# Scratch memset ahead of the causal clearing on the Pool engine in the attention phase

A Trainium2 kernel in raw Bass, reviewed for correctness before it was run.

## The reference

~~~python
import numpy as np
import jax
import jax.numpy as jnp
def _softmax(x, axis=-1):
    return jax.nn.softmax(x, axis=axis)
def _gelu(x):
    return jax.nn.gelu(x, approximate=True)
def _silu(x):
    return jax.nn.silu(x)
def _sigmoid(x):
    return jax.nn.sigmoid(x)
def _layernorm(x, axis=-1, eps=1e-05):
    m = jnp.mean(x, axis=axis, keepdims=True)
    v = jnp.var(x, axis=axis, keepdims=True)
    return (x - m) / jnp.sqrt(v + eps)
def _scatter_add(tgt, idx, src, axis=0):
    return tgt.at[idx].add(src)
def _segment_sum(src, seg, n):
    return jax.ops.segment_sum(src, seg, n)
kernel_name = 'mk_lm_tower_d1_tok_ids512_r4_5c5a82'
def setup_inputs(seed: int=0):
    np.random.seed(seed)
    _w = jnp.asarray
    def _rec_inputs():
        import jax
        import jax.numpy as jnp
        _rk = jax.random.key(seed)
        x = jax.random.randint(jax.random.fold_in(_rk, 1), (16, 512), 0, 12564, jnp.int32)
        return x
    x = _rec_inputs()
    def _L0_tok_setup():
        import jax, jax.numpy as jnp
        import numpy as np
        VOCAB = 50257
        PROJ_DIM = 128
        B, S = (8, 1024)
        key = jax.random.key(seed)
        kx, kw = jax.random.split(key)
        x = jax.random.randint(kx, (B, S), 0, VOCAB)
        W = jax.random.normal(kw, (PROJ_DIM, VOCAB), dtype=jnp.float32) * 0.02
        return {'x': x, 'W': W}
    _L0_tok_all = _L0_tok_setup()
    _L0_tok_in = {k: v for k, v in _L0_tok_all.items() if k in ('W',)}
    del _L0_tok_all
    def _L0_attn_setup():
        import jax, jax.numpy as jnp
        import numpy as np
        SQRT_DK = np.sqrt(512.0).astype(np.float32)
        key = jax.random.key(seed)
        k1, k2, k3 = jax.random.split(key, 3)
        x = jax.random.normal(k1, (16, 512, 128), dtype=jnp.float32)
        W1 = jax.random.normal(k2, (128, 10), dtype=jnp.float32) * 0.05
        W2 = jax.random.normal(k3, (10, 128), dtype=jnp.float32) * 0.05
        return {'x': x, 'W1': W1, 'W2': W2}
    _L0_attn_all = _L0_attn_setup()
    _L0_attn_in = {k: v for k, v in _L0_attn_all.items() if k in ('W1', 'W2')}
    del _L0_attn_all
    def _L0_ffn_setup():
        import jax, jax.numpy as jnp
        import numpy as np
        D = 128
        H = 8
        K = 4
        HD = D // H
        def _ln(x, w, b, eps=1e-05):
            m = x.mean(-1, keepdims=True)
            v = ((x - m) ** 2).mean(-1, keepdims=True)
            return (x - m) / jnp.sqrt(v + eps) * w + b
        def _spatial_experts(xn, idx, in_w, in_b, out_w, out_b):
            W = in_w[idx]
            qkv = jnp.einsum('btd,bed->bte', xn, W) + in_b[idx][:, None, :]
            q, k, v = jnp.split(qkv, 3, axis=-1)
            B, T, _ = xn.shape
            q = q.reshape(B, T, H, HD) * HD ** (-0.5)
            k = k.reshape(B, T, H, HD)
            v = v.reshape(B, T, H, HD)
            att = jax.nn.softmax(jnp.einsum('bthd,bshd->bhts', q, k), axis=-1)
            o = jnp.einsum('bhts,bshd->bthd', att, v).reshape(B, T, D)
            return jnp.einsum('btd,bod->bto', o, out_w[idx]) + out_b[idx][:, None, :]
        def _temporal_experts(xt, idx, qw, qb, kw, kb, vw, vb, pw, pb):
            B, T, _ = xt.shape
            q = (jnp.einsum('btd,bod->bto', xt, qw[idx]) + qb[idx][:, None, :]).reshape(B, T, H, HD)
            k = (jnp.einsum('btd,bod->bto', xt, kw[idx]) + kb[idx][:, None, :]).reshape(B, T, H, HD)
            v = (jnp.einsum('btd,bod->bto', xt, vw[idx]) + vb[idx][:, None, :]).reshape(B, T, H, HD)
            logits = jnp.einsum('bthd,bshd->bhts', q, k) * HD ** (-0.5)
            causal = jnp.tril(jnp.ones((T, T), dtype=bool))
            logits = jnp.where(causal, logits, -jnp.inf)
            att = jax.nn.softmax(logits, axis=-1)
            o = jnp.einsum('bhts,bshd->bthd', att, v).reshape(B, T, D)
            o = jnp.einsum('btd,bod->bto', o, pw[idx]) + pb[idx][:, None, :]
            return xt + o
        def _cross_mha(q_in, kv_in, in_w, in_b, out_w, out_b):
            B, T, _ = q_in.shape
            S = kv_in.shape[1]
            Wq, Wk, Wv = (in_w[:D], in_w[D:2 * D], in_w[2 * D:])
            bq, bk, bv = (in_b[:D], in_b[D:2 * D], in_b[2 * D:])
            q = (q_in @ Wq.T + bq).reshape(B, T, H, HD) * HD ** (-0.5)
            k = (kv_in @ Wk.T + bk).reshape(B, S, H, HD)
            v = (kv_in @ Wv.T + bv).reshape(B, S, H, HD)
            att = jax.nn.softmax(jnp.einsum('bthd,bshd->bhts', q, k), axis=-1)
            o = jnp.einsum('bhts,bshd->bthd', att, v).reshape(B, T, D)
            return o @ out_w.T + out_b
        key = jax.random.key(seed)
        ks = iter(jax.random.split(key, 40))
        B, T = (64, 64)
        p = lambda *shape: jax.random.normal(next(ks), shape, dtype=jnp.float32) * 0.02
        inp = {'x': jax.random.normal(next(ks), (B, T, D), dtype=jnp.float32), 'router_w1': p(128, D), 'router_b1': jnp.zeros((128,), jnp.float32), 'router_w2': p(2 * K, 128), 'router_b2': jnp.zeros((2 * K,), jnp.float32), 'norm_s_w': jnp.ones((D,), jnp.float32), 'norm_s_b': jnp.zeros((D,), jnp.float32), 'norm_t_w': jnp.ones((D,), jnp.float32), 'norm_t_b': jnp.zeros((D,), jnp.float32), 'sp_in_w': p(K, 3 * D, D), 'sp_in_b': jnp.zeros((K, 3 * D), jnp.float32), 'sp_out_w': p(K, D, D), 'sp_out_b': jnp.zeros((K, D), jnp.float32), 'tq_w': p(K, D, D), 'tq_b': jnp.zeros((K, D), jnp.float32), 'tk_w': p(K, D, D), 'tk_b': jnp.zeros((K, D), jnp.float32), 'tv_w': p(K, D, D), 'tv_b': jnp.zeros((K, D), jnp.float32), 'tp_w': p(K, D, D), 'tp_b': jnp.zeros((K, D), jnp.float32), 'cross_in_w': p(3 * D, D), 'cross_in_b': jnp.zeros((3 * D,), jnp.float32), 'cross_out_w': p(D, D), 'cross_out_b': jnp.zeros((D,), jnp.float32), 'norm_mlp_w': jnp.ones((D,), jnp.float32), 'norm_mlp_b': jnp.zeros((D,), jnp.float32), 'mlp_w1': p(4 * D, D), 'mlp_b1': jnp.zeros((4 * D,), jnp.float32), 'mlp_w2': p(D, 4 * D), 'mlp_b2': jnp.zeros((D,), jnp.float32)}
        return inp
    _L0_ffn_all = _L0_ffn_setup()
    _L0_ffn_in = {k: v for k, v in _L0_ffn_all.items() if k in ('router_w1', 'router_b1', 'router_w2', 'router_b2', 'norm_s_w', 'norm_s_b', 'norm_t_w', 'norm_t_b', 'sp_in_w', 'sp_in_b', 'sp_out_w', 'sp_out_b', 'tq_w', 'tq_b', 'tk_w', 'tk_b', 'tv_w', 'tv_b', 'tp_w', 'tp_b', 'cross_in_w', 'cross_in_b', 'cross_out_w', 'cross_out_b', 'norm_mlp_w', 'norm_mlp_b', 'mlp_w1', 'mlp_b1', 'mlp_w2', 'mlp_b2')}
    del _L0_ffn_all
    return {'x': x, 'L0_tok_W': _L0_tok_in['W'], 'L0_attn_W1': _L0_attn_in['W1'], 'L0_attn_W2': _L0_attn_in['W2'], 'L0_ffn_router_w1': _L0_ffn_in['router_w1'], 'L0_ffn_router_b1': _L0_ffn_in['router_b1'], 'L0_ffn_router_w2': _L0_ffn_in['router_w2'], 'L0_ffn_router_b2': _L0_ffn_in['router_b2'], 'L0_ffn_norm_s_w': _L0_ffn_in['norm_s_w'], 'L0_ffn_norm_s_b': _L0_ffn_in['norm_s_b'], 'L0_ffn_norm_t_w': _L0_ffn_in['norm_t_w'], 'L0_ffn_norm_t_b': _L0_ffn_in['norm_t_b'], 'L0_ffn_sp_in_w': _L0_ffn_in['sp_in_w'], 'L0_ffn_sp_in_b': _L0_ffn_in['sp_in_b'], 'L0_ffn_sp_out_w': _L0_ffn_in['sp_out_w'], 'L0_ffn_sp_out_b': _L0_ffn_in['sp_out_b'], 'L0_ffn_tq_w': _L0_ffn_in['tq_w'], 'L0_ffn_tq_b': _L0_ffn_in['tq_b'], 'L0_ffn_tk_w': _L0_ffn_in['tk_w'], 'L0_ffn_tk_b': _L0_ffn_in['tk_b'], 'L0_ffn_tv_w': _L0_ffn_in['tv_w'], 'L0_ffn_tv_b': _L0_ffn_in['tv_b'], 'L0_ffn_tp_w': _L0_ffn_in['tp_w'], 'L0_ffn_tp_b': _L0_ffn_in['tp_b'], 'L0_ffn_cross_in_w': _L0_ffn_in['cross_in_w'], 'L0_ffn_cross_in_b': _L0_ffn_in['cross_in_b'], 'L0_ffn_cross_out_w': _L0_ffn_in['cross_out_w'], 'L0_ffn_cross_out_b': _L0_ffn_in['cross_out_b'], 'L0_ffn_norm_mlp_w': _L0_ffn_in['norm_mlp_w'], 'L0_ffn_norm_mlp_b': _L0_ffn_in['norm_mlp_b'], 'L0_ffn_mlp_w1': _L0_ffn_in['mlp_w1'], 'L0_ffn_mlp_b1': _L0_ffn_in['mlp_b1'], 'L0_ffn_mlp_w2': _L0_ffn_in['mlp_w2'], 'L0_ffn_mlp_b2': _L0_ffn_in['mlp_b2']}
def reference(x, L0_tok_W, L0_attn_W1, L0_attn_W2, L0_ffn_router_w1, L0_ffn_router_b1, L0_ffn_router_w2, L0_ffn_router_b2, L0_ffn_norm_s_w, L0_ffn_norm_s_b, L0_ffn_norm_t_w, L0_ffn_norm_t_b, L0_ffn_sp_in_w, L0_ffn_sp_in_b, L0_ffn_sp_out_w, L0_ffn_sp_out_b, L0_ffn_tq_w, L0_ffn_tq_b, L0_ffn_tk_w, L0_ffn_tk_b, L0_ffn_tv_w, L0_ffn_tv_b, L0_ffn_tp_w, L0_ffn_tp_b, L0_ffn_cross_in_w, L0_ffn_cross_in_b, L0_ffn_cross_out_w, L0_ffn_cross_out_b, L0_ffn_norm_mlp_w, L0_ffn_norm_mlp_b, L0_ffn_mlp_w1, L0_ffn_mlp_b1, L0_ffn_mlp_w2, L0_ffn_mlp_b2):
    import jax
    import jax.numpy as jnp
    def _L0_tok_ref(x, W):
        import jax, jax.numpy as jnp
        import numpy as np
        VOCAB = 50257
        PROJ_DIM = 128
        B, S = (8, 1024)
        return jnp.take(W.T, x, axis=0)
    def _L0_attn_ref(x, W1, W2):
        import jax, jax.numpy as jnp
        import numpy as np
        SQRT_DK = np.sqrt(512.0).astype(np.float32)
        B, A, D = x.shape
        left = jnp.einsum('bad,dr->bar', x, W1)
        right = jnp.einsum('rd,bcd->brc', W2, x)
        scores = jnp.einsum('bar,brc->bac', left, right)
        attn = jax.nn.softmax(scores / SQRT_DK, axis=-1)
        out = jnp.einsum('bac,bcd->bad', attn, x)
        return out
    def _L0_ffn_ref(x, router_w1, router_b1, router_w2, router_b2, norm_s_w, norm_s_b, norm_t_w, norm_t_b, sp_in_w, sp_in_b, sp_out_w, sp_out_b, tq_w, tq_b, tk_w, tk_b, tv_w, tv_b, tp_w, tp_b, cross_in_w, cross_in_b, cross_out_w, cross_out_b, norm_mlp_w, norm_mlp_b, mlp_w1, mlp_b1, mlp_w2, mlp_b2):
        import jax, jax.numpy as jnp
        import numpy as np
        D = 128
        H = 8
        K = 4
        HD = D // H
        def _ln(x, w, b, eps=1e-05):
            m = x.mean(-1, keepdims=True)
            v = ((x - m) ** 2).mean(-1, keepdims=True)
            return (x - m) / jnp.sqrt(v + eps) * w + b
        def _spatial_experts(xn, idx, in_w, in_b, out_w, out_b):
            W = in_w[idx]
            qkv = jnp.einsum('btd,bed->bte', xn, W) + in_b[idx][:, None, :]
            q, k, v = jnp.split(qkv, 3, axis=-1)
            B, T, _ = xn.shape
            q = q.reshape(B, T, H, HD) * HD ** (-0.5)
            k = k.reshape(B, T, H, HD)
            v = v.reshape(B, T, H, HD)
            att = jax.nn.softmax(jnp.einsum('bthd,bshd->bhts', q, k), axis=-1)
            o = jnp.einsum('bhts,bshd->bthd', att, v).reshape(B, T, D)
            return jnp.einsum('btd,bod->bto', o, out_w[idx]) + out_b[idx][:, None, :]
        def _temporal_experts(xt, idx, qw, qb, kw, kb, vw, vb, pw, pb):
            B, T, _ = xt.shape
            q = (jnp.einsum('btd,bod->bto', xt, qw[idx]) + qb[idx][:, None, :]).reshape(B, T, H, HD)
            k = (jnp.einsum('btd,bod->bto', xt, kw[idx]) + kb[idx][:, None, :]).reshape(B, T, H, HD)
            v = (jnp.einsum('btd,bod->bto', xt, vw[idx]) + vb[idx][:, None, :]).reshape(B, T, H, HD)
            logits = jnp.einsum('bthd,bshd->bhts', q, k) * HD ** (-0.5)
            causal = jnp.tril(jnp.ones((T, T), dtype=bool))
            logits = jnp.where(causal, logits, -jnp.inf)
            att = jax.nn.softmax(logits, axis=-1)
            o = jnp.einsum('bhts,bshd->bthd', att, v).reshape(B, T, D)
            o = jnp.einsum('btd,bod->bto', o, pw[idx]) + pb[idx][:, None, :]
            return xt + o
        def _cross_mha(q_in, kv_in, in_w, in_b, out_w, out_b):
            B, T, _ = q_in.shape
            S = kv_in.shape[1]
            Wq, Wk, Wv = (in_w[:D], in_w[D:2 * D], in_w[2 * D:])
            bq, bk, bv = (in_b[:D], in_b[D:2 * D], in_b[2 * D:])
            q = (q_in @ Wq.T + bq).reshape(B, T, H, HD) * HD ** (-0.5)
            k = (kv_in @ Wk.T + bk).reshape(B, S, H, HD)
            v = (kv_in @ Wv.T + bv).reshape(B, S, H, HD)
            att = jax.nn.softmax(jnp.einsum('bthd,bshd->bhts', q, k), axis=-1)
            o = jnp.einsum('bhts,bshd->bthd', att, v).reshape(B, T, D)
            return o @ out_w.T + out_b
        pooled = x.mean(axis=1)
        h = jax.nn.gelu(pooled @ router_w1.T + router_b1, approximate=False)
        route = jax.nn.softmax(h @ router_w2.T + router_b2, axis=-1)
        idx_s = jnp.argmax(route[:, :K], axis=-1)
        idx_t = jnp.argmax(route[:, K:], axis=-1)
        xn = _ln(x, norm_s_w, norm_s_b)
        spatial_out = _spatial_experts(xn, idx_s, sp_in_w, sp_in_b, sp_out_w, sp_out_b)
        xt = _ln(x, norm_t_w, norm_t_b)
        temporal_out = _temporal_experts(xt, idx_t, tq_w, tq_b, tk_w, tk_b, tv_w, tv_b, tp_w, tp_b)
        fused = _cross_mha(spatial_out, temporal_out, cross_in_w, cross_in_b, cross_out_w, cross_out_b)
        x = x + fused
        h2 = _ln(x, norm_mlp_w, norm_mlp_b)
        x = x + (jax.nn.gelu(h2 @ mlp_w1.T + mlp_b1, approximate=False) @ mlp_w2.T + mlp_b2)
        return x
    h = _L0_tok_ref(x, L0_tok_W)
    h = h + _L0_attn_ref(_layernorm(h, axis=-1), L0_attn_W1, L0_attn_W2)
    h = h + _L0_ffn_ref(_layernorm(h, axis=-1), L0_ffn_router_w1, L0_ffn_router_b1, L0_ffn_router_w2, L0_ffn_router_b2, L0_ffn_norm_s_w, L0_ffn_norm_s_b, L0_ffn_norm_t_w, L0_ffn_norm_t_b, L0_ffn_sp_in_w, L0_ffn_sp_in_b, L0_ffn_sp_out_w, L0_ffn_sp_out_b, L0_ffn_tq_w, L0_ffn_tq_b, L0_ffn_tk_w, L0_ffn_tk_b, L0_ffn_tv_w, L0_ffn_tv_b, L0_ffn_tp_w, L0_ffn_tp_b, L0_ffn_cross_in_w, L0_ffn_cross_in_b, L0_ffn_cross_out_w, L0_ffn_cross_out_b, L0_ffn_norm_mlp_w, L0_ffn_norm_mlp_b, L0_ffn_mlp_w1, L0_ffn_mlp_b1, L0_ffn_mlp_w2, L0_ffn_mlp_b2)
    return h
_drawn_inputs = setup_inputs
def setup_inputs(seed=0):
    import zlib
    import numpy as np
    out = dict(_drawn_inputs(seed))
    spreads = {'L0_ffn_router_b1': (0.0, 0.8),
     'L0_ffn_router_b2': (0.0, 2.0),
     'L0_ffn_norm_s_w': (1.0, 0.6),
     'L0_ffn_norm_s_b': (0.0, 2.0),
     'L0_ffn_norm_t_w': (1.0, 0.6),
     'L0_ffn_norm_t_b': (0.0, 0.8),
     'L0_ffn_sp_in_b': (0.0, 2.0),
     'L0_ffn_sp_out_b': (0.0, 2.0),
     'L0_ffn_tq_b': (0.0, 2.0),
     'L0_ffn_tk_b': (0.0, 2.0),
     'L0_ffn_tv_b': (0.0, 0.8),
     'L0_ffn_tp_b': (0.0, 0.8),
     'L0_ffn_cross_in_b': (0.0, 0.408),
     'L0_ffn_cross_out_b': (0.0, 0.1),
     'L0_ffn_norm_mlp_w': (1.0, 0.6),
     'L0_ffn_norm_mlp_b': (0.0, 0.8),
     'L0_ffn_mlp_b1': (0.0, 0.302),
     'L0_ffn_mlp_b2': (0.0, 0.1)}
    factors = {'L0_ffn_router_w1': 8.0,
     'L0_ffn_router_w2': 8.0,
     'L0_ffn_sp_in_w': 64.0,
     'L0_ffn_sp_out_w': 64.0,
     'L0_ffn_tq_w': 8.0,
     'L0_ffn_tk_w': 8.0,
     'L0_ffn_tv_w': 8.0,
     'L0_ffn_tp_w': 8.0}
    for name, (base, spread) in spreads.items():
        noise = np.random.default_rng([zlib.crc32(name.encode()), seed]).standard_normal(out[name].shape)
        drawn = base * np.exp(spread * noise) if base else spread * noise
        out[name] = jnp.asarray(drawn.astype(out[name].dtype))
    for name, factor in factors.items():
        out[name] = (out[name] * factor).astype(out[name].dtype)
    return out
~~~

## The kernel before

This version passed the check below.

Parts that the change does not touch are left out, as marked.

~~~python
from contextlib import ExitStack
import concourse.bass as bass
from concourse import mybir
ALU = mybir.AluOpType
ACT = mybir.ActivationFunctionType
AX_X = mybir.AxisListType.X
F32 = mybir.dt.float32
BF16 = mybir.dt.bfloat16
I32 = mybir.dt.int32
U32 = mybir.dt.uint32
P = 128
B, T = 16, 512
NB = T // P
H, HD = 8, 16
K = 4
F = 4 * P
NPART = 3
Q_PARTS = (0, 0, 0, 1, 1, 2)
K_PARTS = (0, 1, 2, 0, 1, 0)
NPROD = len(Q_PARTS)
RA = NPROD * HD
RB = RA + NPART
GQ = H // 4
EPS = 1e-5
SCALE = HD ** -0.5
SCALE_D = 512.0 ** -0.5
NEG = -1e30
EXP_AND_LN = 6
GELU_SET = 10
TURN_AT, NEGATE_AT = 1, 1
PROJECT_AT = (4, 7, 10)
HIGH_AT, MIDDLE_AT = (4, 7), (9, 12)
WEIGH_AT = 3
VALUES_AT = 10
GROUP_1_AT, GROUP_2_AT = 28, 12
SWAP_AT, RECIP_AT = 17, 20
OUTPUT_AT, KEEP_AT = 30, 31
LAG = 8
TILES = H * NB
RL, RC = 3, 3
W_Q, W_K, W_V, W_BQ, W_BK, W_BV = 0, P, 2 * P, 3 * P, 3 * P + 1, 3 * P + 2
IN_COLS = W_BV + P
O_W, O_B = 0, P
OUT_COLS = P + 1
DESK = (("mC", "qT", "kT", "vT", "oT"), ("mS", "qC", "kC", "vC", "oC"), ("mT", "qS", "kS", "vS", "oS"))
DESK_BATCH = {"mC": -2, "qT": 0, "kT": 0, "vT": 0, "oT": -1, "mS": 0, "qC": -1, "kC": -1, "vC": -1, "oC": -2,
              "mT": 0, "qS": 1, "kS": 1, "vS": 1, "oS": 0}
STEADY = (2, B - 1)
LAST = B + 2
# ... lines 50 to 56 left out
DESK_FIRST = desk_count(STEADY[0])
DESK_USES = sum(len(s) for s in DESK)
# ... lines 59 to 81 left out
def program(nc, x_ids, table, w12, router_w1, router_b1, router_w2, router_b2, norms, s_in, s_out, t_in, t_out,
            c_in, c_out, c_bias, mlp_w1, mlp_b1, mlp_w2, mlp_b2, out):
    out_v = out.rearrange("b (n p) d -> b p n d", p=P)
    with ExitStack() as ctx:
        ident = ctx.enter_context(nc.sbuf_tensor("ident", [P, P], F32))
        low = ctx.enter_context(nc.sbuf_tensor("low", [P, 1], F32))
        high = ctx.enter_context(nc.sbuf_tensor("high", [P, 1], F32))
        eps_t = ctx.enter_context(nc.sbuf_tensor("eps_t", [P, NB], F32))
        minus_half = ctx.enter_context(nc.sbuf_tensor("minus_half", [P, NB], F32))
        norm_cols = ctx.enter_context(nc.sbuf_tensor("norm_cols", [P, 6], F32))
        expert = ctx.enter_context(nc.sbuf_tensor("expert", [1, 2 * B], I32))
        X = ctx.enter_context(nc.sbuf_tensor("X", [P, B * NB, P + 2], F32))
        xhatT = ctx.enter_context(nc.sbuf_tensor("xhatT", [P, B, T], F32))
        psum = ctx.enter_context(nc.psum_tensor("psum", [P, 8, 512], F32))
        scrap = ctx.enter_context(nc.sbuf_tensor("scrap", [1, 1], F32))
# ... lines 97 to 116 left out
def embed_and_mix(nc, shared, x_ids, table, w12, router_w1, router_b1, router_w2, router_b2, norms, out_v):
    scrap, ident, low, high, eps_t, minus_half, norm_cols, expert, X, xhatT, psum = shared
    with ExitStack() as ctx:
        def sb(name, shape, dt=F32):
            return ctx.enter_context(nc.sbuf_tensor(name, shape, dt))
        def sem(name):
            return ctx.enter_context(nc.semaphore(name))
# ... lines 124 to 198 left out
        MAXIMA, LR, TURN, POOLED = 4, 5, 6, 7
        LOADS = 7
        HALF_AT = B
        LO_LAG, SCORE_LAG, MAX_LAG = 4, 6, 7
        with nc.Block() as block:
            @block.sync
            def _(sp):
# ... lines 206 to 237 left out
                sp.wait_ge(expert_in, 16)
            @block.gpsimd
            def _(pool):
                nc.gpsimd.memset(ident[:], 0.0)
                nc.gpsimd.memset(mean_col[:], 1.0 / T)
                nc.gpsimd.memset(eps_t[:], EPS)
                nc.gpsimd.memset(minus_half[:], -0.5)
                nc.gpsimd.iota(place[:], pattern=[[1, K]], base=-K, channel_multiplier=0,
                               allow_small_or_imprecise_dtypes=True).then_inc(consts, 1)
                pool.wait_ge(consts, 1)
                nc.gpsimd.affine_select(out=ident[:], in_=ident[:], compare_op=ALU.not_equal, fill=1.0, base=0,
                                        pattern=[[-1, P]], channel_multiplier=1).then_inc(consts, 1)
                pool.wait_ge(loaded, 16 * LOADS)
                def fetch(b):
                    if b >= 2:
                        pool.wait_ge(got[b % 2], 64 * (b // 2))
                    for n in range(NB):
                        nc.gpsimd.indirect_dma_start(
                            h[:, NB * b + n, :], None, table,
                            bass.IndirectOffsetOnAxis(ap=ids[:, NB * b + n:NB * b + n + 1].bitcast(U32), axis=0),
                        ).then_inc(got[b % 2], 16)
                def low_part(b):
                    pool.wait_ge(lr_mid, b + 1)
                    nc.gpsimd.tensor_tensor(parts[:, 2, b, :], rem[:, b, :], parts[:, 1, b, :], ALU.subtract)\
                        .then_inc(lr_lo, 1)
                for b in range(B + LO_LAG):
# ... lines 264 to 267 left out
                def root(stats, var, done, number, mv, vare, rstd, used=None):
                    pool.wait_ge(stats, number + 1)
                    at_least(pool, done, number)
                    nc.gpsimd.tensor_tensor(vare[:], mv[:, :, 1], eps_t[:], ALU.add).then_inc(var, 1)
                    pool.wait_ge(var, number + 1)
                    if used:
                        at_least(pool, used, number)
                    nc.gpsimd.tensor_tensor(rstd, vare[:], minus_half[:], ALU.pow).then_inc(done, 1)
                def roots(b, odd):
                    if exists(b):
# ... lines 278 to 441 left out
                        last = nc.scalar.activation(xh[:, n, :], xs[:, odd, n, :], ACT.Identity,
                                                    bias=shift3[:, n:n + 1], scale=rstd3_t[:, n:n + 1])
                    last.then_inc(xh_ready, 1)
                def soften_and_keep(b, odd):
                    if exists(b + 1):
                        soften(b + 1, 1 - odd)
                    if exists(b - 3):
                        keep(b - 3, 1 - odd)
                    if exists(b - 2):
                        again(b - 2, odd)
                soften(0, 0)
                halves_of_pairs(act, soften_and_keep, 2, B // 2 - 1, B // 2 + 2)
                act.wait_ge(r_pe, 1)
                nc.scalar.activation(rh[:], psum[:, 0, 0:B], ACT.Gelu, bias=rb1[:]).then_inc(r_act, 1)
                act.wait_ge(r_dve, 4)
                nc.scalar.activation(rex[:], rl[:], ACT.Exp, bias=rsc[:, 1:2], accum_out=rsc[:, 2:3]).then_inc(r_act, 1)
            @block.tensor
            def _(pe):
                pe.wait_ge(consts, 2)
                pe.wait_ge(loaded, 16 * LOADS)
                def turn_maxima(half):
                    pe.wait_ge(reduced, B * half + B)
                    at_least(pe, neg_step, 5 * half)
                    nc.tensor.transpose(psum[0:B * NB // 2, MAXIMA, 0:P],
                                        mx[:, B * NB // 2 * half:B * NB // 2 * (half + 1)], ident[:])\
                        .then_inc(max_turned, 1)
                def factors(b, odd):
                    if isinstance(b, int) and b == HALF_AT:
                        turn_maxima(0)
                    if exists(b - SCORE_LAG):
                        c = b - SCORE_LAG
                        pe.wait_ge(stacked, 16 * 2 * NPROD * (pair_of(c, odd) + 1))
                        for n in range(NB):
                            if n % 2 == 0:
                                at_least(pe, reduced, 2 * c - 1 + n // 2)
                            last = nc.tensor.matmul(
                                psum[:, n, :], qsd[0:RA, bass.ds(c, 1), P * n:P * n + P].rearrange("p o t -> p (o t)"),
                                ksd[0:RA, bass.ds(c, 1), :].rearrange("p o t -> p (o t)"), start=True, stop=True)
                            if n % 2 == 1:
                                last.then_inc(scored, 1)
                    if exists(b):
                        pe.wait_ge(normed1, b + 1)
                        at_least(pe, xT_ready, b)
                        for n in range(NB):
                            last = nc.tensor.transpose(psum[:, TURN, P * n:P * n + P], xs[:, odd, n, :], ident[:])
                        last.then_inc(turned1, 1)
                    if exists(b):
                        pe.wait_ge(xT_ready, b + 1)
                        at_least(pe, lr_rem, b)
                        nc.tensor.matmul(psum[0:64, LR, :], w12_t[:], xT[:], start=True, stop=True).then_inc(lr_ready, 1)
                halves_of_pairs(pe, factors, (SCORE_LAG + 1) // 2 + 1, B // 2, (B + SCORE_LAG + 1) // 2)
                turn_maxima(1)
                def logits(b):
                    at_least(pe, exped, b)
                    for n in range(NB):
                        last = nc.tensor.matmul(
                            psum[:, n, :], ksd[0:RB, bass.ds(b, 1), P * n:P * n + P].rearrange("p o t -> p (o t)"),
                            qsd[0:RB, bass.ds(b, 1), :].rearrange("p o t -> p (o t)"), start=True, stop=True)
                    last.then_inc(logits_in, 1)
                def mix(b, odd):
                    pe.wait_ge(exped, b + 1)
                    at_least(pe, h2_ready, b)
                    for n in range(NB):
                        for s in range(NB):
                            last = nc.tensor.matmul(
                                psum[:, 4 + n // 2, 256 * (n % 2):256 * (n % 2) + P + 1],
                                probs[:, odd, s, P * n:P * n + P],
                                X[:, bass.ds(NB * b + s, 1), 0:P + 1].rearrange("p o d -> p (o d)"),
                                start=(s == 0), stop=(s == NB - 1))
                    last.then_inc(summed, 1)
                def turn(b, odd):
                    pe.wait_ge(x_ready, b + 1)
                    for n in range(NB):
                        last = nc.tensor.matmul(psum[:, POOLED, bass.ds(b, 1)], xs[:, odd, n, :], mean_col[:],
                                                start=(n == 0), stop=(n == NB - 1))
                    last.then_inc(pooled_in, 1)
                    pe.wait_ge(xh_ready, b + 1)
                    at_least(pe, xhatT_kept, b)
                    for n in range(NB):
                        last = nc.tensor.transpose(psum[:, TURN, P * n:P * n + P], xh[:, n, :], ident[:])
                    last.then_inc(turned2, 1)
                def mix_and_turn(b, odd):
                    if isinstance(b, int) and b == B // 2 - 3:
                        pe.wait_ge(rows_in[1], 16 * NPART)
                    if exists(b + 1):
                        logits(b + 1)
                    if exists(b):
                        mix(b, odd)
                    if exists(b - 3):
                        turn(b - 3, 1 - odd)
                pe.wait_ge(rows_in[0], 16 * NPART)
                pe.wait_ge(x_kept, B)
                pe.wait_ge(neg_step, 6)
                logits(0)
                halves_of_pairs(pe, mix_and_turn, 3, B // 2 - 1, B // 2 + 2)
                pe.wait_ge(r_dve, 1)
                pe.wait_ge(exped, B)
                nc.tensor.matmul(psum[:, 0, 0:B], rw1[:], pooled[:], start=True, stop=True).then_inc(r_pe, 1)
                pe.wait_ge(r_act, 1)
                nc.tensor.matmul(psum[0:B, 1, 0:2 * K], rh[:], rw2[:], start=True, stop=True).then_inc(r_pe, 1)
def attend(nc, shared, s_in, s_out, t_in, t_out, c_in, c_out, c_bias):
    scrap, ident, low, high, eps_t, minus_half, norm_cols, expert, X, xhatT, psum = shared
    with ExitStack() as ctx:
        def sb(name, shape, dt=F32):
            return ctx.enter_context(nc.sbuf_tensor(name, shape, dt))
        def sem(name):
            return ctx.enter_context(nc.semaphore(name))
        KINDS = "STC"
        ident_bf = sb("ident_bf", [P, P], BF16)
        mask_row = sb("mask_row", [P, P], BF16)
        w_in = {k: sb(f"w_in_{k}", [P, IN_COLS]) for k in KINDS}
        w_out = {k: sb(f"w_out_{k}", [P, OUT_COLS]) for k in KINDS}
        ob = sb("ob", [P, P])
        qs = {k: sb(f"qs_{k}", [P, H, T], BF16) for k in KINDS}
        ks = {k: sb(f"ks_{k}", [P, H, T], BF16) for k in KINDS}
        va = {k: sb(f"va_{k}", [P, NB, GQ, 4, 32]) for k in KINDS}
        mx = {k: sb(f"mx_{k}", [P, TILES]) for k in KINDS}
        xn = sb("xn", [P, T])
        xt = sb("xt", [P, T])
        scaled = sb("scaled", [P, T])
        xres = sb("xres", [P, T])
        s_outT = sb("s_outT", [P, T])
        t_outT = sb("t_outT", [P, T])
        f32 = [sb(f"f32_{c}", [P, T]) for c in "qk"]
        rem = [sb(f"rem_{c}", [P, T]) for c in "qk"]
        parts = [sb(f"parts_{c}", [P, NPART, T], BF16) for c in "qk"]
        ng = sb("ng2", [TILES, P])
        ng_r = sb("ng2_r", [TILES, P])
        ng_p = sb("ng2_p", [TILES, NPART, P], BF16)
        probs = sb("probs2", [P, 2, 4, T])
        u_all = sb("u_all", [P, T])
        s_all = sb("s_all", [P, T])
        u_high = sb("u_high", [P, T])
        s_high = sb("s_high", [P, T])
        s_right = sb("s_right", [P, T])
        s_log = sb("s_log", [P, T])
        s_recip = sb("s_recip", [P, T])
        oT = sb("oT", [P, T])
        consts = sem("consts2")
        ones_in = sem("ones_in")
        w_fixed = sem("w_fixed")
        win_in = {k: sem(f"win_in_{k}") for k in "ST"}
        wout_in = {k: sem(f"wout_in_{k}") for k in "ST"}
        scaled_in = sem("scaled_in")
        affine_done = sem("affine_done")
        desk_full = sem("desk_full")
        desk_free = sem("desk_free")
        f32_done, hi_done, rem_done, mid_done, lo_done = (
            sem(n) for n in ("f32_done", "hi_done", "rem_done", "mid_done", "lo_done"))
        v_ready = {k: sem(f"v_ready_{k}") for k in KINDS}
        stack_in = {k: sem(f"stack_in_{k}") for k in KINDS}
        rows_in = {k: sem(f"rows_in_{k}") for k in KINDS}
        scored = sem("scored2")
        reduced = sem("reduced2")
        neg_step = sem("neg_step2")
        logits_in = sem("logits_in2")
        exped = sem("exped2")
        summed = sem("summed2")
        low_out = sem("low_out")
        high_out = sem("high_out")
        cleared = sem("cleared")
        s_merged, u_merged = sem("s_merged"), sem("u_merged")
        swapped = sem("swapped")
        logged = sem("logged")
        recip = sem("recip2")
        o_ready = sem("o_ready")
        x_biased = sem("x_biased")
        LOGITS, SUMS, DESK_BANK = RL, RL + RC, RL + RC + 1
        desk = psum[:, DESK_BANK, :]
        sums = psum[:, SUMS, :]
        def affine_no(i, slot):
            if isinstance(i, int) and i == B:
                return 3 * (B - 1) + 2
            return 3 * i + 1 + slot if not isinstance(i, int) or i else 1 + slot
        def input_no(name, b):
            if name == "xres":
                return affine_no(b + 1, 0)
            if isinstance(b, int) and b == 0:
                return ("xn", "xt").index(name)
            return affine_no(b - 1, 1 + ("xn", "xt").index(name))
        def units(i, slot):
            return ((("T", i), ("S", i), ("C", i - 2), ("T", i - 1)),
                    (("C", i - 1), ("T", i), ("S", i), ("C", i - 2)),
                    (("S", i + 1), ("C", i - 1), ("T", i), ("S", i)))[slot]
        def before(kind, b):
            if kind == "T":
                return "S", b
            if kind == "C":
                return ("C", b - 1) if isinstance(b, int) and b == B - 1 else ("T", b + 1)
            if isinstance(b, int) and b < 2:
                return ("T", 0) if b else None
            return "C", b - 2
        def first_key(kind, tile):
            return P * (tile // 4 % NB) if kind == "T" else 0
        def whole_loop(eng, slot_program):
            for i in range(STEADY[0]):
                for slot in range(3):
                    slot_program(i, slot)
            nc.disable_value_cache = True
            with eng.Fori(STEADY[0], STEADY[1]) as i:
                for slot in range(3):
                    slot_program(i, slot)
            nc.disable_value_cache = False
            for i in range(STEADY[1], LAST):
                for slot in range(3):
                    slot_program(i, slot)
        with nc.Block() as block:
            @block.sync
            def _(sp):
                def weights(kind, b, tile, packs, done, use):
                    if isinstance(b, int) and b >= B:
                        return
                    if not isinstance(b, int) or b >= 1:
                        sp.wait_ge(desk_free, desk_use(use, b - 1) + 1)
                    e = sp.value_load(expert[0:1, bass.ds(2 * b + "ST".index(kind), 1)], min_val=0, max_val=K - 1)
                    sp.dma_start(tile[:], packs[bass.ds(e, 1), :, :].rearrange("o p n -> p (o n)")).then_inc(done, 16)
                def stack(kind, b):
                    if exists(b):
                        if not isinstance(b, int) or b >= 1:
                            sp.wait_ge(logits_in, TILES * (unit_no(kind, b - 1) + 1))
                        for c, (tile, order) in enumerate(((qs[kind], Q_PARTS), (ks[kind], K_PARTS))):
                            sp.wait_ge(lo_done, 2 * unit_no(kind, b) + c + 1)
                            sp.wait_ge(mid_done, 2 * unit_no(kind, b) + c + 1)
                            for g in range(NPROD):
                                sp.dma_start(tile[HD * g:HD * g + HD, :, :],
                                             parts[c][:, order[g], :]).then_inc(stack_in[kind], 16)
                def slot_program(i, slot):
                    (kn, bn), _, (kb, bb), _ = units(i, slot)
                    if exists(bb):
                        sp.wait_ge(neg_step, 5 * (unit_no(kb, bb) + 1))
                        for k in range(NPART):
                            sp.dma_start(qs[kb][RA + k:RA + k + 1, :, :].rearrange("o h (n t) -> o (h n) t", t=P),
                                         ng_p[:, k, :]).then_inc(rows_in[kb], 16)
                    if slot == 0:
                        weights("S", i + 1, w_in["S"], s_in, win_in["S"], "vS")
                    if slot == 1:
                        weights("T", i + 1, w_in["T"], t_in, win_in["T"], "vT")
                        weights("S", i, w_out["S"], s_out, wout_in["S"], "oS")
                        weights("T", i, w_out["T"], t_out, wout_in["T"], "oT")
                    stack(kn, bn)
                weights("S", 0, w_in["S"], s_in, win_in["S"], "vS")
                weights("T", 0, w_in["T"], t_in, win_in["T"], "vT")
                for tile, source in ((w_in["C"], c_in), (w_out["C"], c_out), (ob, c_bias)):
                    sp.dma_start(tile[:], source).then_inc(w_fixed, 16)
                stack("S", 0)
                whole_loop(sp, slot_program)
            @block.gpsimd
            def _(pool):
                def affine(to, b, norm, name):
                    number = input_no(name, b)
                    at_least(pool, affine_done, number)
                    w, s = (norm_cols[:, c:c + 1].broadcast_to([P, T]) for c in (2 * norm, 2 * norm + 1))
                    nc.gpsimd.tensor_tensor(scaled[:], xhatT[:, bass.ds(b, 1), :].rearrange("p o t -> p (o t)"), w,
                                            ALU.mult).then_inc(scaled_in, 1)
                    pool.wait_ge(scaled_in, number + 1)
                    nc.gpsimd.tensor_tensor(to[:], scaled[:], s, ALU.add).then_inc(affine_done, 1)
                def split(kind, b, between=None):
                    if not exists(b):
                        if between:
                            between()
                        return
                    for c in range(2):
                        n = 2 * unit_no(kind, b) + c
                        pool.wait_ge(hi_done, n + 1)
                        at_least(pool, mid_done, n - 1)
                        nc.gpsimd.tensor_tensor(rem[c][:], f32[c][:], parts[c][:, 0, :], ALU.subtract)\
                            .then_inc(rem_done, 1)
                    if between:
                        between()
                    for c in range(2):
                        pool.wait_ge(mid_done, 2 * unit_no(kind, b) + c + 1)
                        nc.gpsimd.tensor_tensor(parts[c][:, 2, :], rem[c][:], parts[c][:, 1, :], ALU.subtract)\
                            .then_inc(lo_done, 1)
                def clear(b, q):
                    if not exists(b):
                        return
                    pool.wait_ge(exped, TILES * unit_no("T", b) + 4 * q + 4)
                    t0 = first_key("T", 4 * q)
                    at = probs[:, q % 2, :, t0:t0 + P]
                    nc.gpsimd.affine_select(out=at, in_=at, compare_op=ALU.is_ge, fill=0.0, base=0,
                                            pattern=[[0, 4], [1, P]], channel_multiplier=-1).then_inc(cleared, 1)
                def slot_program(i, slot):
                    (kn, bn), _, _, (ko, bo) = units(i, slot)
                    if slot == 0:
                        clear(i - 1, 5)
                        clear(i - 1, 6)
                    split(kn, bn, (lambda: clear(i - 1, 7)) if slot == 0 else None)
                    if slot == 2:
                        clear(i, 0)
                    if exists(bo):
                        u = unit_no(ko, bo)
                        pool.wait_ge(high_out, u + 1)
                        pool.wait_ge(low_out, u + 1)
                        nc.gpsimd.tensor_tensor(s_all[:], s_all[:], s_high[:], ALU.add).then_inc(s_merged, 1)
                        nc.gpsimd.tensor_tensor(u_all[:], u_all[:], u_high[:], ALU.add).then_inc(u_merged, 1)
                    if slot == 2:
                        clear(i, 1)
                        clear(i, 2)
                    if slot == 0 and exists(i - 1):
                        if not isinstance(i, int) or i >= 2:
                            pool.wait_ge(desk_free, desk_use("oT", i - 2) + 1)
                        affine(xres, i - 1, 1, "xres")
                    if slot == 1 and exists(i - 2):
                        xb = X[:, bass.ds(NB * (i - 2), NB), 0:P]
                        nc.gpsimd.tensor_tensor(xb, xb, ob[:].unsqueeze(1).broadcast_to([P, NB, P]), ALU.add)\
                            .then_inc(x_biased, 1)
                    if exists(bo):
                        u = unit_no(ko, bo)
                        pool.wait_ge(recip, u + 1)
                        pool.wait_ge(u_merged, u + 1)
                        at_least(pool, desk_full, (desk_use("o" + before(ko, bo)[0], before(ko, bo)[1]) + 1)
                                 if before(ko, bo) else 0)
                        nc.gpsimd.tensor_tensor(oT[:], u_all[:], s_recip[:], ALU.mult).then_inc(o_ready, 1)
                    if slot == 2:
                        clear(i, 3)
                        clear(i, 4)
                    if slot == 1 and exists(i + 1):
                        pool.wait_ge(desk_full, desk_use("vS", i) + 1)
                        affine(xn, i + 1, 0, "xn")
                    if slot == 2 and exists(i + 1):
                        pool.wait_ge(desk_full, desk_use("vT", i) + 1)
                        affine(xt, i + 1, 1, "xt")
                affine(xn, 0, 0, "xn")
                nc.gpsimd.memset(mask_row[:], 0.0)
                for k in KINDS:
                    last = nc.gpsimd.memset(va[k][:], 1.0)
                last.then_inc(ones_in, 1)
                split("S", 0)
                pool.wait_ge(ones_in, 1)
                nc.gpsimd.affine_select(out=mask_row[:], in_=mask_row[:], compare_op=ALU.is_ge, fill=NEG, base=0,
                                        pattern=[[-1, P]], channel_multiplier=1).then_inc(consts, 1)
                affine(xt, 0, 1, "xt")
                pool.wait_ge(w_fixed, 48)
                whole_loop(pool, slot_program)
            @block.vector
            def _(dve):
                nc.vector.memset(ks["S"][RA:P, :, :], 1.0)
                nc.vector.tensor_copy(ident_bf[:], ident[:])
                def reduce(kind, b, n):
                    u = unit_no(kind, b)
                    dve.wait_ge(scored, TILES * u + n + 1)
                    last_key = P * (n % NB + 1) if kind == "T" else T
                    nc.vector.tensor_reduce(mx[kind][:, n:n + 1], psum[:, ring_place(kind, b, n, RL), 0:last_key], AX_X, ALU.max)\
                        .then_inc(reduced, 1)
                def negate(kind, b):
                    u = unit_no(kind, b)
                    dve.wait_ge(desk_full, desk_use("m" + kind, b) + 1)
                    nc.vector.tensor_scalar(ng[:], desk[0:TILES, 0:P], -1.0, None, ALU.mult).then_inc(desk_free, 1)
                    dve.wait_ge(desk_free, desk_use("m" + kind, b) + 1)
                    if before(kind, b):
                        pk, pb = before(kind, b)
                        dve.wait_ge(rows_in[pk], 16 * NPART * (pb + 1))
                    nc.vector.tensor_copy(ng_p[:, 0, :], ng[:]).then_inc(neg_step, 1)
                    dve.wait_ge(neg_step, 5 * u + 1)
                    nc.vector.tensor_tensor(ng_r[:], ng[:], ng_p[:, 0, :], ALU.subtract).then_inc(neg_step, 1)
                    dve.wait_ge(neg_step, 5 * u + 2)
                    nc.vector.tensor_copy(ng_p[:, 1, :], ng_r[:]).then_inc(neg_step, 1)
                    dve.wait_ge(neg_step, 5 * u + 3)
                    nc.vector.tensor_tensor(ng_p[:, 2, :], ng_r[:], ng_p[:, 1, :], ALU.subtract).then_inc(neg_step, 2)
                def values(kind, b):
                    if not exists(b):
                        return
                    dve.wait_ge(desk_full, desk_use("v" + kind, b) + 1)
                    if not isinstance(b, int) or b >= 1:
                        dve.wait_ge(summed, 8 * (unit_no(kind, b - 1) + 1))
                    for g in range(GQ):
                        last = nc.vector.tensor_tensor(
                            va[kind][:, :, g, :, HD * g:HD * g + HD],
                            desk.rearrange("p (n g j d) -> p n g j d", n=NB, g=GQ, j=4)[:, :, g],
                            w_in[kind][:, W_BV + 64 * g:W_BV + 64 * g + 64].rearrange("p (j d) -> p j d", j=4)
                            .unsqueeze(1).broadcast_to([P, NB, 4, HD]), ALU.add)
                        if g == 0:
                            last.then_inc(v_ready[kind], 1)
                        else:
                            last.then_inc(desk_free, 1)
                def swap(kind, b):
                    u = unit_no(kind, b)
                    dve.wait_ge(s_merged, u + 1)
                    at_least(dve, logged, u)
                    settle(nc, scrap)
                    nc.vector.stream_shuffle(s_right[:], s_all[:], mask=list(range(HD, 32)) + list(range(HD)))\
                        .then_inc(swapped, 1)
                def slot_program(i, slot):
                    (kn, bn), (ka, ba), (kb, bb), (ko, bo) = units(i, slot)
                    for n in range(TILES):
                        if exists(ba):
                            reduce(ka, ba, n)
                        if n == NEGATE_AT and exists(bb):
                            negate(kb, bb)
                        if n == VALUES_AT:
                            values(kn, bn)
                        if exists(bo):
                            if n == SWAP_AT:
                                swap(ko, bo)
                            if n == KEEP_AT and ko == "T":
                                at = desk_use("oT", bo)
                                dve.wait_ge(desk_full, at + 1)
                                dve.wait_ge(affine_done, input_no("xres", bo) + 1)
                                if not isinstance(bo, int) or bo >= 1:
                                    dve.wait_ge(desk_full, desk_use("vC", bo - 1) + 1)
                                nc.vector.scalar_tensor_tensor(out=t_outT[:], in0=desk, scalar=w_out["T"][:, O_B:O_B + 1],
                                                               in1=xres[:], op0=ALU.add, op1=ALU.add)\
                                    .then_inc(desk_free, 1)
                            if n == KEEP_AT and ko == "C":
                                dve.wait_ge(desk_full, desk_use("oC", bo) + 1)
                                dve.wait_ge(x_biased, bo + 1)
                                xb = X[:, bass.ds(NB * bo, NB), 0:P]
                                nc.vector.tensor_tensor(xb, xb, desk.rearrange("p (n d) -> p n d", n=NB), ALU.add)\
                                    .then_inc(desk_free, 1)
                dve.wait_ge(ones_in, 1)
                values("S", 0)
                for k in KINDS:
                    if k != "S":
                        last = nc.vector.memset(ks[k][RA:P, :, :], 1.0)
# ... lines 856 to 1040 left out
def feed_forward(nc, shared, mlp_w1, mlp_b1, mlp_w2, mlp_b2, out_v):
    scrap, ident, low, high, eps_t, minus_half, norm_cols, expert, X, xhatT, psum = shared
    with ExitStack() as ctx:
        def sb(name, shape, dt=F32):
            return ctx.enter_context(nc.sbuf_tensor(name, shape, dt))
        def sem(name):
            return ctx.enter_context(nc.semaphore(name))
# ... lines 1048 to 1069 left out
        TURN, DOWN = (0, 6), (5, 7)
        with nc.Block() as block:
            @block.sync
            def _(sp):
# ... lines 1074 to 1093 left out
                sp.wait_ge(stored[1], 8 * B)
            @block.gpsimd
            def _(pool):
                def sequence(b, odd):
                    if exists(b):
                        pool.wait_ge(stats, b + 1)
                        nc.gpsimd.tensor_tensor(vare[:], mv[:, :, 1], eps_t[:], ALU.add).then_inc(var, 1)
                        pool.wait_ge(var, b + 1)
                        nc.gpsimd.tensor_tensor(rstd[:], vare[:], minus_half[:], ALU.pow).then_inc(root, 1)
                    if exists(b - 4):
                        c = b - 4
# ... lines 1105 to 1107 left out
                        at_least(pool, y_ready, c)
                        nc.gpsimd.tensor_tensor(base[:], h2[:, odd, :, :], X[:, bass.ds(NB * c, NB), 0:P], ALU.add)\
                            .then_inc(base_a, 1)
                        pool.wait_ge(base_a, c + 1)
                        nc.gpsimd.tensor_tensor(base[:], base[:], b2[:].unsqueeze(1).broadcast_to([P, NB, P]), ALU.add)\
                            .then_inc(base_b, 1)
                halves_of_pairs(pool, sequence, 3, B // 2, B // 2 + 2)
# ... lines 1115 to 1199 left out
def kernel(**inputs):
# ... lines 1201 to 1241 left out
    for name, value in given.items():
        arrays[f"in_{name}"] = np.ascontiguousarray(value)
        args.append(nc.dram_tensor(f"in_{name}", value.shape, mybir.dt.from_np(value.dtype), kind="ExternalInput").ap())
    args.append(nc.dram_tensor("out_0", (B, T, P), F32, kind="ExternalOutput").ap())
# ... lines 1246 to 1249 left out
~~~

## The change

The attention phase zeroes the masked triangle of the temporal probabilities with an `affine_select` on the Pool engine, once per group of four tiles. The change puts a tiny Pool memset between the wait for the exponentials and that `affine_select`, much as the Vector stream already calls `settle(nc, scrap)` before its shuffle. The memset gets its own one-element tensor so that it shares no bytes with the Vector engine's `scrap`. Results and the semaphore protocol are meant to stay as they were.

~~~diff
--- before.py
+++ after.py
@@ -573,8 +573,9 @@
         s_all = sb("s_all", [P, T])
         u_high = sb("u_high", [P, T])
         s_high = sb("s_high", [P, T])
         s_right = sb("s_right", [P, T])
+        pool_scrap = sb("pool_scrap", [1, 1])
         s_log = sb("s_log", [P, T])
         s_recip = sb("s_recip", [P, T])
         oT = sb("oT", [P, T])
         consts = sem("consts2")
@@ -716,8 +717,9 @@
                     if not exists(b):
                         return
                     pool.wait_ge(exped, TILES * unit_no("T", b) + 4 * q + 4)
                     t0 = first_key("T", 4 * q)
+                    nc.gpsimd.memset(pool_scrap[:], 0.0)
                     at = probs[:, q % 2, :, t0:t0 + P]
                     nc.gpsimd.affine_select(out=at, in_=at, compare_op=ALU.is_ge, fill=0.0, base=0,
                                             pattern=[[0, 4], [1, P]], channel_multiplier=-1).then_inc(cleared, 1)
                 def slot_program(i, slot):
~~~

## The check

The check is the build for the chip, then a run in the instruction-level simulator with its race detector on. The run must end, and the outputs must be finite and agree with the reference within bounds. The ways it can end:

A. it passes
B. a data race: two accesses to the same memory (SBUF, PSUM or DRAM) that nothing orders, a PSUM bank conflict among them
C. a semaphore race: a wait that different increments can meet, or an increment or clear that is not ordered with a wait and can change what the wait sees
D. deadlock or hang: instructions wait on each other for ever, whether the build finds the cycle, the simulator stops, or the run times out
E. NaN or inf turns up in an output or on the way
F. wrong values: finite, but they differ from the reference by more than the check allows
G. a read of memory that was never written or still holds another tile's data, or an access out of bounds
H. the build refuses the kernel: no space, an operand or instruction that the hardware rules do not allow, or a check of the builder such as low-precision accumulation
I. the chip stops the program with an error

## The review, before the run

The change adds one SBUF tensor, `pool_scrap`, and one Pool instruction per executed `clear`. Nothing reads `pool_scrap`.

**Least trusted place: repeated Pool writes to the same four bytes.** `nc.gpsimd.memset(pool_scrap[:], 0.0)` carries no increment and runs 8 times per batch, 128 times over the 16 batches.
- Slot 0 calls `clear(i - 1, 5)` and `clear(i - 1, 6)` back to back. Slot 2 does the same with 1 and 2, and with 3 and 4.
- Before the q=6 memset the Pool waits for `exped` at `TILES * u + 28`.
- Group 6 uses `probs[:, 0]`, so its exponentials need group 4 to have been summed, and hence cleared. Group 5 sits in `probs[:, 1]`.
- From the visible lines, with `LAG = 8`, that wait does not prove that the clear of group 5 has completed. Two consecutive memsets therefore have only Pool program order between them.

Is program order enough?
- Both memsets write partition 0, which belongs to Q7 core 0. The Trainium skill's "GPSIMD Engine Reference" says each core takes the next instruction after finishing its own share, and that the hazard is reading partitions another core wrote.
- Here the same core writes the same constant, and there is no reader. No value or order can be wrong.
- A strict detector that wants a semaphore between any two overlapping writes of one engine would still report it.
- The kernel does wait on Pool's own semaphore before overwriting a buffer that Pool itself read, as in `at_least(pool, affine_done, number)` before `scaled`. That leaves real doubt.
- The `settle` body is not shown. Its successive calls before the shuffle are in any case ordered through `s_merged` and `swapped`, so it does not settle the question.

**Other engines on `pool_scrap`.** No other engine touches it. It is separate from `scrap`, so the Vector stream cannot conflict with it.

**The data path of `clear`.** The order `pool.wait_ge(exped, ...)`, memset, `affine_select(...).then_inc(cleared, 1)` is preserved. The memset stands after the wait and neither reads nor writes `probs`. `affine_select` still has its wait ahead of it and still issues the only `cleared` increment.

**Counts.** The memset has no `then_inc`, so `cleared`, `exped`, `s_merged`, `u_merged` and `o_ready` keep their totals in the prologue, in `Fori(2, 15)` and in the tail. `if not exists(b): return` comes before the new line, so absent batches add nothing.

**Deadlock.** There is no new wait. The memset only lengthens the Pool stream and cannot close a cycle.

**Space.** The shared tensors take about 66.8 KB per partition, of which `X` is 33,280 bytes and `xhatT` 32,768. The attention tensors take about 131.7 KB: `qs` and `ks` 49,152, `probs` 16,384, `va` 12,288, and the rest. The sum is near 198.5 KB against roughly 213 KB usable. A one-element tensor fits even when padded.

**Alignment.** `s_log`, `s_recip` and `oT` move by the size of the new slot. They are fp32 and need a multiple of 4, which a one-element fp32 allocation keeps.

**Operand legality.** An fp32 memset into SBUF on Pool is already used for `ident` and `va`. A `[1, 1]` shape is legal, as the existing `scrap` tensor shows. No PSUM is involved.

**Uninitialised reads and numerics.** `pool_scrap` is never an input, and no arithmetic changes.

**Reuse across phases.** The slot lies in the attention phase's region like its neighbours, so whatever separates that phase's block from the others for those tensors covers this one as well. Each memset is followed on Pool by an `affine_select` whose `cleared` increment completes after it.

The only open risk is how strictly the detector treats unsynchronised same-engine writes. An in-order write pair on one core with no reader is the mildest case, so a pass is somewhat more likely.

A 0.56, B 0.37, C 0.01, D 0.02, E 0.005, F 0.01, G 0.005, H 0.015, I 0.005

Forecast: A

## The result

The version failed with a data race.

~~~text
RaceCondition: Single-core race (core 0)
WRITE(pool_scrap) without proper synchronization with prior op WRITE(pool_scrap) which is Pool instruction #179, but this WRITE is only synchronized with Pool instructions through #176.
Prior Instruction I-3130 :  PL Memset wait:S[exped2]>=36 out=[dt.float32@pool_scrap_set:[[1, 1], [1, 1]]] mode=Const constant=0 
Current Instruction I-3137 :  PL Memset wait:S[exped2]>=40 out=[dt.float32@pool_scrap_set:[[1, 1], [1, 1]]] mode=Const constant=0 
~~~

## The repair

A later version passed the same check. Against the failing version:

~~~diff
--- before.py
+++ after.py
@@ -568,19 +568,19 @@
         ng = sb("ng2", [TILES, P])
         ng_r = sb("ng2_r", [TILES, P])
         ng_p = sb("ng2_p", [TILES, NPART, P], BF16)
         probs = sb("probs2", [P, 2, 4, T])
         u_all = sb("u_all", [P, T])
         s_all = sb("s_all", [P, T])
         u_high = sb("u_high", [P, T])
         s_high = sb("s_high", [P, T])
         s_right = sb("s_right", [P, T])
-        pool_scrap = sb("pool_scrap", [1, 1])
+        pool_scrap = sb("pool_scrap", [1, 9])
         s_log = sb("s_log", [P, T])
         s_recip = sb("s_recip", [P, T])
         oT = sb("oT", [P, T])
         consts = sem("consts2")
         ones_in = sem("ones_in")
         w_fixed = sem("w_fixed")
         win_in = {k: sem(f"win_in_{k}") for k in "ST"}
         wout_in = {k: sem(f"wout_in_{k}") for k in "ST"}
         scaled_in = sem("scaled_in")
@@ -712,19 +712,19 @@
                     for c in range(2):
                         pool.wait_ge(mid_done, 2 * unit_no(kind, b) + c + 1)
                         nc.gpsimd.tensor_tensor(parts[c][:, 2, :], rem[c][:], parts[c][:, 1, :], ALU.subtract)\
                             .then_inc(lo_done, 1)
                 def clear(b, q):
                     if not exists(b):
                         return
                     pool.wait_ge(exped, TILES * unit_no("T", b) + 4 * q + 4)
                     t0 = first_key("T", 4 * q)
-                    nc.gpsimd.memset(pool_scrap[:], 0.0)
+                    nc.gpsimd.tensor_tensor(pool_scrap[:, q:q + 1], pool_scrap[:, 8:9], pool_scrap[:, 8:9], ALU.add)
                     at = probs[:, q % 2, :, t0:t0 + P]
                     nc.gpsimd.affine_select(out=at, in_=at, compare_op=ALU.is_ge, fill=0.0, base=0,
                                             pattern=[[0, 4], [1, P]], channel_multiplier=-1).then_inc(cleared, 1)
                 def slot_program(i, slot):
                     (kn, bn), _, _, (ko, bo) = units(i, slot)
                     if slot == 0:
                         clear(i - 1, 5)
                         clear(i - 1, 6)
                     split(kn, bn, (lambda: clear(i - 1, 7)) if slot == 0 else None)
@@ -758,18 +758,19 @@
                         clear(i, 3)
                         clear(i, 4)
                     if slot == 1 and exists(i + 1):
                         pool.wait_ge(desk_full, desk_use("vS", i) + 1)
                         affine(xn, i + 1, 0, "xn")
                     if slot == 2 and exists(i + 1):
                         pool.wait_ge(desk_full, desk_use("vT", i) + 1)
                         affine(xt, i + 1, 1, "xt")
                 affine(xn, 0, 0, "xn")
+                nc.gpsimd.memset(pool_scrap[:], 0.0)
                 nc.gpsimd.memset(mask_row[:], 0.0)
                 for k in KINDS:
                     last = nc.gpsimd.memset(va[k][:], 1.0)
                 last.then_inc(ones_in, 1)
                 split("S", 0)
                 pool.wait_ge(ones_in, 1)
                 nc.gpsimd.affine_select(out=mask_row[:], in_=mask_row[:], compare_op=ALU.is_ge, fill=NEG, base=0,
                                         pattern=[[-1, P]], channel_multiplier=1).then_inc(consts, 1)
                 affine(xt, 0, 1, "xt")
~~~

## Which parts matter

Each of these was run through the same check:

- only the part of the repair at lines 577 to 577 (from `pool_scrap = sb("pool_scrap", [1, 1])`) of the failing version: failed with a data race, as before
- only the part of the repair at lines 721 to 721 (from `nc.gpsimd.memset(pool_scrap[:], 0.0)`) of the failing version: was refused by the build ("IndexError: slice (Some(8), Some(9), None) for dimension 1 is out of range [0, 1] for [1, 1] /   line 777, in _: whole_loop(pool, slot_program) /   line 640, in whole_loop: slot_program(i, slot)")
- only the part of the repair at lines 767 to 767 (from `nc.gpsimd.memset(mask_row[:], 0.0)`) of the failing version: failed with a data race, as before
- the repair without its part at lines 577 to 577 (from `pool_scrap = sb("pool_scrap", [1, 1])`) of the failing version: was refused by the build ("IndexError: slice (Some(8), Some(9), None) for dimension 1 is out of range [0, 1] for [1, 1] /   line 778, in _: whole_loop(pool, slot_program) /   line 640, in whole_loop: slot_program(i, slot)")
- the repair without its part at lines 721 to 721 (from `nc.gpsimd.memset(pool_scrap[:], 0.0)`) of the failing version: failed with a data race, as before
- the repair without its part at lines 767 to 767 (from `nc.gpsimd.memset(mask_row[:], 0.0)`) of the failing version: read memory that it had not written, or went out of bounds ("RuntimeError: Attempt to read data for sbuf tensor pool_scrap (id: 98) accessed memory that's potentially conflicting with /   - ng_r (line 121, ")

## Why

**The fault.** The failing version puts this line into every executed `clear`:

`nc.gpsimd.memset(pool_scrap[:], 0.0)`

It always writes the same four bytes and has no `then_inc`, and in the reported pair nothing makes the Pool wait for the previous one to finish. The detector refuses two overlapping Pool writes that only program order separates.

**Which pair.** The two writes carry `S[exped2]>=36` and `S[exped2]>=40`. The wait in `clear` is `TILES * unit_no("T", b) + 4 * q + 4`, with `TILES` = 32 and q from 0 to 7. The value 36 can only be unit 1 with q = 0, and 40 can only be unit 1 with q = 1. By `before`, S of batch 0 has no predecessor and T of batch 0 follows it, so unit 1 is T of batch 0. These are `clear(i, 0)` and `clear(i, 1)` in slot 2 at i = 0, the first two clears that execute.

**What the second write had waited for.** Between the two memsets the Pool issues the first `affine_select` and, since `units` gives S of batch 0 as the fourth unit of slot 2, the two merge additions. The waits there do not cover the first memset:
- `high_out` and `low_out` concern unit 0.
- `exped` at 40 concerns group 1, which lies in `probs[:, 1]` and does not need group 0 to have been cleared.
- The first `affine_select` increments `cleared`, but no later wait before the second memset depends on that.

The message puts the first memset at #179 and the known Pool progress at #176. This fits the preceding `split`. If the count covers engine instructions only, the two low-part subtractions are #177 and #178, and #176 is the second `rem` subtraction, whose completion the `mid_done` wait would imply. That reading is an inference, because the code that raises `mid_done` is left out.

**The repair.** The decisive part is the replaced instruction at line 721. It writes `pool_scrap[:, q:q + 1]`, so the eight clears of one batch write eight different columns. A column returns only in the next batch, and the full repair's pass shows that the detector accepts that reuse. The words "synchronized with Pool instructions through" suggest why: a wait that follows from a later `cleared` also covers earlier Pool instructions.

The other two parts support it:
- The widening to `[1, 9]` supplies the columns. Without it the build stops with the `IndexError` on slice 8 to 9. Alone, it leaves the memset over the whole tensor, and the race stays.
- The single memset before `ones_in` initialises column 8, which the new `tensor_tensor` reads. Without it the run reads bytes that `pool_scrap` never wrote, which the message ties to `ng_r`. Alone, it leaves the race. `pool.wait_ge(ones_in, 1)` orders it before the first `clear`, because `ones_in` is raised by a later Pool memset.

With line 721 left as it was, the other two parts still fail with the race. The repair cures the reported overlap rather than hiding it, since no two nearby writes share bytes any more.

**Not settled.** The repair changes the instruction kind as well as the address, and no run separates the two. A memset of `pool_scrap[:, q:q + 1]` on a `[1, 8]` tensor should be enough, without the initial memset (not run). Whether the extra instruction achieves anything for the `affine_select` is also not shown.

## On a chip

Only the checker objects, as far as the evidence goes. Both writes store 0.0 in partition 0 and nothing reads `pool_scrap` in the failing version, so either order leaves the same harmless bytes. This rests on the code and on the Trainium skill's "GPSIMD Engine Reference", whose Pool-to-Pool hazard concerns a read of partitions that a different core wrote.

## The review in hindsight

The review found the cause and the right place, then chose A. It wrote that two consecutive memsets "have only Pool program order between them", which is the race, and set it aside with "An in-order write pair on one core with no reader is the mildest case". That argues about damage on the chip, while the check asks whether anything orders two accesses to the same memory.

The step left open was whether the detector excuses same-engine write pairs, and the review leaned to yes. The printed code gave evidence against that, though in the examples below the later instruction also reads the bytes: the passing kernel waits on Pool's own semaphore between Pool instructions on the same bytes. Examples are `pool.wait_ge(consts, 1)` between the memset and the `affine_select` of `ident`, and `pool.wait_ge(scaled_in, number + 1)`. The review cited one such wait, for `scaled`, and still leaned to a pass.

It also listed the pairs 5/6, 1/2 and 3/4 and left out 0/1. That is the first pair to execute and the one reported. The two merge additions between those clears do not order the two memsets, and their waits concern another unit.

## What to carry to other kernels

A scratch write that nothing reads is still a write. If it repeats on the same bytes without a semaphore chain between repeats, the race detector can report it, as here on Pool, even on one engine with the same constant. For each added dummy instruction, find the wait that proves the previous one finished, or give neighbouring repeats different bytes and find that wait for each reuse of the same bytes. If the dummy also reads, initialise its operand first: the repair without its initial memset failed on a read of bytes that its tensor had not written.
